# A change to a kernel

A Trainium2 kernel in raw Bass. Each change is traced through the code before it is run; then its result is given, and at the end why.

## The inputs

From the reference program:

~~~python
kernel_name = 'mk_gnn_resnorm_d4_gnn_r16_6b7445'
~~~

The reference program's inputs, by name, type and shape:

~~~text
x: float32 [3125, 128]
src: int32 [103125]
dst: int32 [103125]
edge_attr_128: float32 [103125, 128]
edge_type_4: int32 [103125]
edge_weight: float32 [103125]
L0_gnn_social_weight: float32 [128, 128]
L1_gnn_W_et: float32 [4, 128, 128]
L1_gnn_b_et: float32 [4, 128]
L1_gnn_W_ih: float32 [384, 128]
L1_gnn_b_ih: float32 [384]
L1_gnn_W_hh: float32 [384, 128]
L1_gnn_b_hh: float32 [384]
L1_gnn_i_w: float32 [128, 256]
L1_gnn_i_b: float32 [128]
L1_gnn_j_w: float32 [128, 128]
L1_gnn_j_b: float32 [128]
L2_gnn_W1a: float32 [128, 128]
L2_gnn_b1a: float32 [128]
L2_gnn_W1b: float32 [128, 128]
L2_gnn_b1b: float32 [128]
L2_gnn_W2a: float32 [128, 128]
L2_gnn_b2a: float32 [128]
L2_gnn_W2b: float32 [128, 128]
L2_gnn_b2b: float32 [128]
L3_gnn_WA: float32 [128, 128]
L3_gnn_bA: float32 [128]
L3_gnn_WB: float32 [128, 128]
L3_gnn_bB: float32 [128]
L3_gnn_WC: float32 [128, 128]
L3_gnn_bC: float32 [128]
L3_gnn_WE: float32 [128, 128]
L3_gnn_bE: float32 [128]
L3_gnn_Wres: float32 [128, 128]
L3_gnn_bres: float32 [128]
~~~

## The kernel

This version passes the check below. Parts that the changes do not touch are left out, as marked.

~~~python
from contextlib import ExitStack
import numpy as np
import concourse.bass as bass
from concourse import mybir
F32 = mybir.dt.float32
I32 = mybir.dt.int32
BF16 = mybir.dt.bfloat16
F16 = mybir.dt.float16
ALU = mybir.AluOpType
ACT = mybir.ActivationFunctionType
AX = mybir.AxisListType
RMAX = bass.bass_isa.ReduceOp.max
N, D, E, K = 3125, 128, 103125, 4
P = 128
TN = 125
NT = N // TN
W = 34
# ... lines 18 to 20 left out
RING = W // 2
NCH = 8
CH = 392
NP = NCH * CH
# ... lines 25 to 27 left out
PRE_LAG, MUL_LAG, S_LAG = 2, 3, 5
# ... lines 29 to 125 left out
OHR = 17
assert NB_S % OHR == 0
def sort_phase(nc, g, sem):
# ... lines 129 to 134 left out
    oh = g.S1[:, 0:NT * W // 2].bitcast(BF16).rearrange("p (b w) -> p b w", w=W)
# ... lines 136 to 142 left out
    with nc.Block() as block:
# ... lines 144 to 167 left out
            def transpose_meta(gi):
                pe.wait_ge(raw_in, (gi + 1) * 64)
                pe.wait_ge(conv_done, gi + 2)
                pe.transpose(g.ps[:, 5, 0:3 * W], g.raww[0:3 * W, :], g.ident[0:3 * W, 0:3 * W])
                pe.transpose(g.ps[:, 6, 0:3 * W], g.meta[0:3 * W, :], g.ident[0:3 * W, 0:3 * W]).then_inc(metaT_done, 1)
# ... lines 173 to 185 left out
        def _(dve):
# ... lines 187 to 225 left out
            def body(gi, finish):
# ... lines 227 to 235 left out
                link(dve.scalar_tensor_tensor(out=f["dc"], in0=m_dst, scalar=wnode[:, bass.ds(gi, 1)], in1=f["mask"],
                                              op0=ALU.add, op1=ALU.mult))
# ... lines 238 to 307 left out
NGR = -(-NBL // 4)
TAKE = 20
RGR = 4
def before_reuse(gr):
    if gr >= RGR:
        return gr - RGR + 1
    last = max(x for x in range(NGR) if x % RGR == gr)
# ... lines 315 to 328 left out
def dense_weighted_phase(nc, g, sem):
# ... lines 330 to 338 left out
    with nc.Block() as block:
# ... lines 340 to 348 left out
        def _(dve):
            with on_path(g, dve, "dense"):
# ... lines 351 to 366 left out
                def body(dt, finish):
                    src, dst, weight = window_tables(dve, g, dt, finish, (g.t_src, g.t_dst, g.t_w), made, copied)
                    for t in range(NB_S):
                        for gr in range(NGR):
                            if t == 8 * gr + TAKE:
                                take(dt, gr)
                            if finish and t + NB_S == 8 * gr + TAKE:
                                take(dt - 1, gr)
                        u = t % OHR
                        if t % 3 == 0:
                            dve.wait_ge(slots_used, dt * NB_S + t + 3)
                        dve.tensor_scalar(ohd[:, u, 0:TN], g.iotaf[:, 0:TN], dst[:, t:t + 1], None, ALU.is_equal)
                        dve.tensor_scalar(ohs[:, u, 0:TN], g.iotaf[:, 0:TN], src[:, t:t + 1], weight[:, t:t + 1],
                                          ALU.is_equal, ALU.mult).then_inc(made, 1)
                def last():
                    for gr in range(NGR):
                        if 8 * gr + TAKE >= NB_S:
                            take(NT - 1, gr)
                over_windows(dve, body, last)
        @block.tensor
        def _(pe):
            with on_path(g, pe, "dense"):
# ... lines 389 to 397 left out
                def body(dt, finish):
                    for b in range(NBL):
                        gr, c = b // 4, b % 4
                        if c == 0:
                            pe.wait_ge(mat_done, dt * NGR + before_reuse(gr) + MC)
                        ts = range(2 * b, min(2 * b + 2, NB_S))
                        pe.wait_ge(made, dt * NB_S + ts[-1] + 1)
                        for t in ts:
                            pe.matmul(g.ps[0:TN, gr % RGR, c * TN:(c + 1) * TN], ohd[:, t % OHR, 0:TN],
                                      ohs[:, t % OHR, 0:TN], start=(t == ts[0]), stop=(t == ts[-1])
                                      ).then_inc(slots_used, 1)
                        if c == 1 and gr:
                            times_x(dt, gr - 1)
                        elif c == 1 and finish:
                            times_x(dt - 1, NGR - 1)
# ... lines 413 to 468 left out
def dense_typed_phase(nc, g, sem):
    made, slots_used, mat_done, agg_done, sums_out, a_ps, chain, copied = (
        sem(s) for s in ("made", "slots_used", "mat_done", "agg_done", "sums_out", "a_ps", "chain", "copied"))
    KT = K * TN
# ... lines 473 to 480 left out
    sums, deg, degt = (t[:, :, :].rearrange("p u f -> p (u f)") for t in (g.msg, g.sig, g.pre))
    sums, deg, degt = sums[:, 0:KT], deg[:, 0:KT], degt[:, 0:TN]
# ... lines 483 to 491 left out
    with nc.Block() as block:
# ... lines 493 to 505 left out
        def _(dve):
            with on_path(g, dve, "dense"):
                dve.sem_inc(sums_out, 2)
                def take_sums(dt):
                    dve.wait_ge(agg_done, dt * NBL + NBL + 2)
                    dve.tensor_scalar(deg, g.ps[:, 4, 0:KT], 1.0, None, ALU.mult)
                    dve.tensor_scalar(sums, g.ps[:, 3, 0:KT], 1.0, None, ALU.mult).then_inc(sums_out, 1)
                    dve.wait_ge(sums_out, dt + 3)
                    dve.tensor_reduce(degt, deg.rearrange("p (k n) -> p n k", k=K), AX.X, ALU.add).then_inc(chain, 1)
                    dve.wait_ge(chain, dt * 2 + 1)
                    dve.tensor_scalar(g.rdeg[:, bass.ds(dt * TN, TN)], degt, 1.0, None, ALU.mult)
# ... lines 517 to 522 left out
                def body(dt, finish):
                    src, code = window_tables(dve, g, dt, finish, (g.t_src, g.t_code), made, copied)
                    for t in range(NB_S):
                        if finish and t == SUMS_AT:
                            take_sums(dt - 1)
                        if finish and t == ACC_AT:
                            finish_sums(dt - 1)
                        u = t % OHR
                        if t % 3 == 0:
                            dve.wait_ge(slots_used, dt * NB_S + t + 3)
                        dve.tensor_scalar(ohs[:, u, 0:TN], g.iotah[:, 0:TN], src[:, t:t + 1], None, ALU.is_equal)
                        dve.tensor_scalar(ohk[u][:, 0:KT], g.iotah[:, 0:KT], code[:, t:t + 1], None, ALU.is_equal
                                          ).then_inc(made, 1)
                def last():
                    take_sums(NT - 1)
                    finish_sums(NT - 1)
                over_windows(dve, body, last)
        @block.tensor
        def _(pe):
            with on_path(g, pe, "dense"):
                pe.sem_inc(slots_used, OHR)
                def aggregate(dt, b):
# ... lines 545 to 548 left out
                    for i, p in enumerate(parts[0:2]):
                        rows = part_tile(p, b) if b < NT else p[0:TN, bass.ds(dt * D, D)]
# ... lines 551 to 562 left out
                def body(dt, finish):
                    for b in range(NBL):
                        pe.wait_ge(mat_done, reuse(dt, b, 3))
                        ts = range(2 * b, min(2 * b + 2, NB_S))
                        pe.wait_ge(made, dt * NB_S + ts[-1] + 1)
                        for t in ts:
                            pe.matmul(g.ps[0:TN, b % 3, 0:KT], ohs[:, t % OHR, 0:TN], ohk[t % OHR][:, 0:KT],
                                      start=(t == ts[0]), stop=(t == ts[-1])).then_inc(slots_used, 1)
                        if b >= LAG:
                            aggregate(dt, b - LAG)
                        elif finish:
                            aggregate(dt - 1, NBL + b - LAG)
                        if finish and b == FINAL_AT:
                            types(dt - 1)
                def last():
                    for b in range(NBL - LAG, NBL):
                        aggregate(NT - 1, b)
                    types(NT - 1)
                over_windows(pe, body, last)
        @block.scalar
        def _(act):
            with on_path(g, act, "dense"):
# ... lines 585 to 588 left out
                with act.Fori(0, NT) as dt:
                    for b in range(NBL):
# ... lines 591 to 594 left out
                        act.activation(mat(b), g.ps[0:TN, b % 3, 0:KT], ACT.Copy).then_inc(mat_done, 1)
def dense_typed_stored_phase(nc, g, sem):
    KT = K * TN
# ... lines 598 to 604 left out
    ps = g.ps[:, :, :].rearrange("p b f -> p (b f)")
# ... lines 606 to 611 left out
    def bank_of(eng, dt):
        par = dt % 2 if isinstance(dt, int) else eng.snap(dt % 2)
        return ps[:, bass.ds(par * 512, KT)]
    with nc.Block() as block:
# ... lines 616 to 626 left out
        def _(pe):
            with on_path(g, pe, "dense"):
# ... lines 629 to 636 left out
                def body(dt, finish):
                    pe.wait_ge(sums_out, dt + 1)
                    to = bank_of(pe, dt)
                    for j, piece in enumerate(pieces):
                        pe.wait_ge(mats_in[j], dt * 16 + 16)
                        for b in range(*first_block[j:j + 2]):
                            for k, p in enumerate(parts[0:2]):
                                rows = part_tile(p, b) if b < NT else p[0:TN, bass.ds(dt * D, D)]
                                u = b - first_block[j]
                                mm = pe.matmul(to, rows, piece[0:TN, u * KT:(u + 1) * KT],
                                               start=(b == 0 and k == 0), stop=(b == NBL - 1 and k == 1))
                            if finish and b == TYPES_AT:
                                types(dt - 1)
                        mm.then_inc(agg_done, 1)
                over_windows(pe, body, lambda: types(NT - 1))
        @block.vector
        def _(dve):
            with on_path(g, dve, "dense"):
                dve.sem_inc(sums_out, 2)
                dve.sem_inc(a_taken)
                with dve.Fori(0, NT) as dt:
# ... lines 658 to 661 left out
                    dve.tensor_tensor(g.acc[:, at], g.ps[:, 5, 0:TN], bias[:, at], ALU.add).then_inc(a_taken, 1)
def whole_window(words):
    return words.bitcast(BF16)
def dense_plain_phase(nc, g, sem):
# ... lines 666 to 669 left out
    oh = [t.bitcast(BF16).rearrange("p (u f) -> p u f", u=OHR)
# ... lines 671 to 673 left out
    ps = g.ps[:, :, :].rearrange("p b f -> p (b f)")
    def bank_of(eng, dt):
        par = dt % 2 if isinstance(dt, int) else eng.snap(dt % 2)
        return ps[:, bass.ds(par * 512 + 2048, TN)]
    with nc.Block() as block:
# ... lines 679 to 689 left out
        def _(dve):
            with on_path(g, dve, "dense"):
                dve.sem_inc(sums_out, 2)
                def take_sums(dt):
                    dve.wait_ge(agg_done, dt * NGR + NGR + GC)
                    dve.tensor_scalar(g.acc[:, bass.ds(dt * TN, TN)], bank_of(dve, dt), 1.0, None, ALU.mult
                                      ).then_inc(sums_out, 1)
                def body(dt, finish):
                    src, dst = window_tables(dve, g, dt, finish, (g.t_src, g.t_dst), made, copied)
                    for t in range(NB_S):
                        if finish and t == TAKE:
                            take_sums(dt - 1)
                        u = t % OHR
                        if t % 3 == 0:
                            dve.wait_ge(slots_used, dt * NB_S + t + 3)
                        dve.tensor_scalar(oh[0][:, u, 0:TN], g.iotah[:, 0:TN], src[:, t:t + 1], None, ALU.is_equal)
                        dve.tensor_scalar(oh[1][:, u, 0:TN], g.iotah[:, 0:TN], dst[:, t:t + 1], None, ALU.is_equal
                                          ).then_inc(made, 1)
                over_windows(dve, body, lambda: take_sums(NT - 1))
        @block.tensor
        def _(pe):
            with on_path(g, pe, "dense"):
                pe.sem_inc(slots_used, OHR)
                def aggregate(dt, gr, to):
# ... lines 714 to 716 left out
                    for b in range(4 * gr, min(4 * gr + 4, NBL)):
                        for i, p in enumerate(parts):
                            rows = part_tile(p, b) if b < NT else p[0:TN, bass.ds(dt * D, D)]
# ... lines 720 to 722 left out
                def body(dt, finish):
                    to = bank_of(pe, dt)
                    before = bank_of(pe, dt - 1) if finish else None
                    for b in range(NBL):
                        gr, c = b // 4, b % 4
                        if c == 0:
                            pe.wait_ge(mat_done, dt * NGR + before_reuse(gr) + MC)
                        ts = range(2 * b, min(2 * b + 2, NB_S))
                        pe.wait_ge(made, dt * NB_S + ts[-1] + 1)
                        for t in ts:
                            pe.matmul(g.ps[0:TN, gr % RGR, c * TN:(c + 1) * TN], oh[0][:, t % OHR, 0:TN],
                                      oh[1][:, t % OHR, 0:TN], start=(t == ts[0]), stop=(t == ts[-1])
                                      ).then_inc(slots_used, 1)
                        if c == 1 and gr:
                            aggregate(dt, gr - 1, to)
                        elif c == 1 and finish:
                            aggregate(dt - 1, NGR - 1, before)
# ... lines 740 to 755 left out
def dense_stored_phase(nc, g, sem):
    U = 5
# ... lines 758 to 761 left out
    rows, attr = g.rows[:, :, :].rearrange("p u f -> p (u f)"), g.attr[:, :, :].rearrange("p u f -> p (u f)")
    mats = [whole_window(t) for t in (rows[:, 0:n], rows[:, n:2 * n], attr[:, 0:n], attr[:, n:2 * n], g.C[:, 0:n])]
    with nc.Block() as block:
# ... lines 765 to 774 left out
        def _(pe):
            with on_path(g, pe, "dense"):
                pe.sem_inc(agg_done, U)
                with pe.Fori(0, NT // U) as i:
                    for u in range(U):
                        pe.wait_ge(mats_in[u], i * 16 + 16)
                        pe.wait_ge(sums_out, i * U + u + 1)
                        for b in range(NBL):
                            for k, p in enumerate(parts):
                                rows = part_tile(p, b) if b < NT else p[0:TN, bass.ds(i * U * D + u * D, D)]
                                mm = pe.matmul(g.ps[:, u, 0:TN], rows, mats[u][0:TN, b * TN:(b + 1) * TN],
# ... lines 786 to 788 left out
        def _(dve):
            with on_path(g, dve, "dense"):
                dve.sem_inc(sums_out, U)
                with dve.Fori(0, NT // U) as i:
                    for u in range(U):
                        dve.wait_ge(agg_done, i * U + u + 1 + U)
                        dve.tensor_scalar(g.acc[:, bass.ds(i * U * TN + u * TN, TN)], g.ps[:, u, 0:TN], 1.0, None,
                                          ALU.mult).then_inc(sums_out, 1)
ET = -(-E // P)
SG, SR = 26, 13
NB, BW = 7, 448
assert ET % SG == 0 and SG % SR == 0 and NB * BW == NP
def scatter_phase(nc, g, sem):
    edges_in, made, idx_now, turn, rows_used, split_done, onehot_done, tile_added, chain, taken, zeroed, zeros_added = (
        sem(s) for s in ("edges_in", "made", "idx_now", "turn", "rows_used", "split_done", "onehot_done",
                         "tile_added", "chain", "taken", "zeroed", "zeros_added"))
# ... lines 805 to 808 left out
    oh = [t[:, 0:NP // 2].bitcast(BF16) for t in (g.S1, g.S2)]
    h1, h2, h3 = (g.attr[:, 0, k * P:(k + 1) * P].bitcast(BF16).rearrange("p (u f) -> p u f", u=2) for k in range(3))
    rest = g.attr[:, 0, 3 * P:5 * P].rearrange("p (u f) -> p u f", u=2)
    zero = g.attr[:, 0, 5 * P:5 * P + BW // 2].bitcast(BF16)
    with nc.Block() as block:
# ... lines 814 to 820 left out
        def _(pool):
            with on_path(g, pool, "general"):
                pool.iota(nodes, [[1, NP]], base=0, channel_multiplier=0,
                          allow_small_or_imprecise_dtypes=True).then_inc(made, 1)
                pool.wait_ge(edges_in, 48)
                with pool.Fori(0, ET // SG) as i:
                    for h in range(SG // SR):
                        pool.wait_ge(rows_used, i * SG + h * SR + 1)
                        pool.sem_inc(turn)
                        pool.tensor_copy(g.gnow[:, h * SR:(h + 1) * SR], dst_i[:, bass.ds(i * SG + h * SR, SR)]).then_inc(idx_now, 1)
                        pool.wait_ge(idx_now, i * 2 + h + 1)
                        pool.sem_inc(turn)
                        for u in range(SR):
                            pool.wait_ge(rows_used, i * SG + h * SR + u + 2)
                            pool.sem_inc(turn)
                            pool.indirect_dma_start(g.rows[:, u, 0:D], None, g.x,
                                                    bass.IndirectOffsetOnAxis(g.gnow[:, h * SR + u:h * SR + u + 1], 0)
                                                    ).then_inc(g.rows_in[u], 16)
        @block.vector
        def _(dve):
            with on_path(g, dve, "general"):
                dve.sem_inc(rows_used, SR + 1)
# ... lines 843 to 847 left out
                with dve.Fori(0, ET // SG) as i:
                    for u in range(SG):
# ... lines 850 to 852 left out
                        dve.wait_ge(tile_added, t + 1)
                        dve.tensor_scalar(oh[b], nodes, src_f[:, bass.ds(t, 1)], None, ALU.is_equal
                                          ).then_inc(onehot_done, 1)
                        dve.wait_ge(g.rows_in[u % SR], (i * 2 + u // SR + 1) * 16)
                        row = g.rows[:, u % SR, 0:D]
# ... lines 858 to 867 left out
                for c in range(NB):
                    dve.tensor_copy(g.acc[:, c * BW:(c + 1) * BW], g.ps[:, c, 0:BW]).then_inc(taken, 1)
        @block.tensor
        def _(pe):
            with on_path(g, pe, "general"):
                pe.sem_inc(tile_added, 2)
# ... lines 874 to 876 left out
                with pe.Fori(0, ET // SG) as i:
                    for u in range(SG):
                        t = i * SG + u
                        b = u % 2
                        pe.wait_ge(onehot_done, t + 1)
                        pe.wait_ge(split_done, t + 1)
                        for part in (h1, h2, h3):
                            for c in range(NB):
                                mm = pe.matmul(g.ps[:, c, 0:BW], part[:, b, :], oh[b][:, c * BW:(c + 1) * BW],
                                               start=False, stop=False, skip_group_check=True)
                        mm.then_inc(tile_added, 1)
                for c in range(NB):
                    mm = pe.matmul(g.ps[:, c, 0:BW], zero[:, 0:P], zero, start=False, stop=True, skip_group_check=True)
                mm.then_inc(zeros_added, 1)
def edge_phase(nc, g, sem, kind, table, width, before, deg=False):
    L1, L3 = kind == "L1", kind == "L3"
    raw_in, conv_done, metaT_done, idx_done = sem("raw_in"), sem("conv_done"), sem("metaT_done"), sem("idx_done")
    rows_in = g.rows_in
    attr_in = [sem(f"attr_in{i}") for i in range(2)]
    idx_now, sp_turn = sem("idx_now"), sem("sp_turn")
    turn, tile_added, onehot_done, acc_done, chain = (
        sem("turn"), sem("tile_added"), sem("onehot_done"), sem("acc_done"), sem("chain"))
    ohT_ps, ohT_done, edge_ps, pre_ps, pre_done, sig_done, msg_done = (
        sem("ohT_ps"), sem("ohT_done"), sem("edge_ps"), sem("pre_ps"), sem("pre_done"), sem("sig_done"),
        sem("msg_done"))
# ... lines 902 to 909 stand in the diff
    wstart = g.wstart[:, :, :].rearrange("p a b -> p (a b)")
    wfirst = g.wfirst[:, :, :].rearrange("p a b -> p (a b)")
    wnode = g.wnode[:, :, :].rearrange("p a b -> p (a b)")
    with nc.Block() as block:
        @block.sync
        def _(sp):
            with on_path(g, sp, "both" if L3 else "general"):
                rounds, _ = rounds_of(sp)
                def load_meta(gi, at):
                    def win(t):
                        return t[bass.ds(at, WIN)].rearrange("(w p) -> w p", p=P)
                    sp.wait_ge(conv_done, gi + 1)
# ... lines 922 to 926 left out
                with sp.Fori(0, rounds * NT) as gi:
                    at = sp.value_load(wstart[0:1, bass.ds(gi, 1)], min_val=0, max_val=E - WIN)
                    load_meta(gi, at)
                    if L3:
                        for half in range(2):
                            sp.wait_ge(edge_ps, gi * W + half * RING + 1)
                            sp.sem_inc(sp_turn)
                            sp.dma_start(g.attr[:, half, :],
                                         g.d_attrT[:, bass.ds(at + half * RING * P, RING * P)]).then_inc(attr_in[half], 16)
                last = sp.snap(rounds * NT)
                at = sp.value_load(wstart[0:1, bass.ds(last, 1)], min_val=0, max_val=E - WIN)
                load_meta(last, at)
        @block.gpsimd
        def _(pool):
            with on_path(g, pool, "both" if L3 else "general"):
                rounds, _ = rounds_of(pool)
                groups = [0, 4, 8, 12, RING, RING + 4, RING + 8, RING + 12, W]
                with pool.Fori(0, rounds * NT) as gi:
                    par = pool.snap((gi % 2) * W)
                    pool.wait_ge(idx_done, gi + 1)
                    pool.sem_inc(turn)
                    for a, b in zip(groups, groups[1:]):
                        pool.wait_ge(rows_done, gi * W + b + 1)
                        pool.sem_inc(turn)
                        if a % RING == 0:
                            half = a // RING
                            pool.tensor_copy(g.gnow[:, a:a + RING], g.gidx[:, bass.ds(par + a, RING)]).then_inc(idx_now, 1)
                            pool.wait_ge(idx_now, gi * 2 + half + 1)
                            pool.sem_inc(turn)
                        for w in range(a, b):
                            pool.indirect_dma_start(g.rows[:, w % RING, 0:width], None, table,
                                                    bass.IndirectOffsetOnAxis(g.gnow[:, w:w + 1], 0)
                                                    ).then_inc(rows_in[w % RING], 16)
        @block.tensor
        def _(pe):
            with on_path(g, pe, "both" if L3 else "general"):
                rounds, slow_rounds = rounds_of(pe)
                base = pe.snap(slow_rounds * (NT * 2 * 16 * before))
                scattered = pe.snap(pe.value_load(g.path[0:1, 0:1], min_val=0, max_val=1) * (ET // SR * 16))
                def transpose_meta(gi):
                    pe.wait_ge(conv_done, gi + 2)
                    pe.transpose(g.ps[:, 6, 0:n_meta * W], g.meta[0:n_meta * W, :],
# ... lines 969 to 975 stand in the diff
                                       start=(w == 0), stop=(w == W - 1))
                    mm.then_inc(tile_added, 1)
                pe.sem_inc(metaT_done)
                pe.sem_inc(edge_ps, CR)
# ... lines 980 to 1016 stand in the diff
                rounds, slow_rounds = rounds_of(dve)
                base = dve.snap(slow_rounds * (NT * 2 * 16 * before))
                scattered = dve.snap(dve.value_load(g.path[0:1, 0:1], min_val=0, max_val=1) * (ET // SR * 16))
                links = 4 if L1 else 3
                def prepare(gi):
                    made = [0]
                    def link(ins):
                        made[0] += 1
                        ins.then_inc(chain, 1)
                        dve.wait_ge(chain, gi * links + made[0])
                    par = dve.snap((gi % 2) * W)
                    ints = 3 * W if L1 else 2 * W
                    dve.wait_ge(raw_in, (gi + 1) * 16 * n_meta)
                    dve.tensor_copy(g.meta[0:ints, :], g.rawi[0:ints, :]).then_inc(conv_done, 1)
                    link(dve.tensor_scalar(g.mask[:, :], g.eidx[:, :], wfirst[:, bass.ds(gi, 1)], None, ALU.is_ge))
                    dve.wait_ge(metaT_done, gi + 2)
                    m = g.ps[:, 6, :]
                    link(dve.scalar_tensor_tensor(out=g.dcol[:, bass.ds(par, W)], in0=m[:, 0:W],
                                                  scalar=wnode[:, bass.ds(gi, 1)], in1=g.mask[:, :],
                                                  op0=ALU.add, op1=ALU.mult))
                    if L1:
                        link(dve.tensor_scalar(g.tmpw[:, :], m[:, 2 * W:3 * W], float(N), None, ALU.mult))
                        link(dve.tensor_tensor(g.gidx[:, bass.ds(par, W)], g.tmpw[:, :], m[:, W:2 * W], ALU.add))
                    else:
                        link(dve.tensor_scalar(g.gidx[:, bass.ds(par, W)], m[:, W:2 * W], 1.0, None, ALU.mult))
                    assert made[0] == links
                    dve.sem_inc(idx_done)
                dve.sem_inc(conv_done)
                dve.sem_inc(acc_done)
                dve.sem_inc(pre_done, 2)
                dve.sem_inc(msg_done, CR)
# ... lines 1048 to 1085 stand in the diff
                if not L3:
                    return
# ... lines 1088 to 1105 stand in the diff
        sem(f"row_out{u}") for u in range(TU)]
    sp_turn = sem("sp_turn")
    MD = M - D if cpart else M
    with nc.Block() as block:
        @block.vector
        def _(dve):
            with on_path(g, dve, "general" if general else "both"):
                dve.sem_inc(rows_done, TU + 1)
                with dve.Fori(0, NT // TU) as i:
                    for u in range(TU):
                        dve.wait_ge(row_ps, i * TU + u + 1)
                        dve.tensor_scalar(g.lt[:, u, :], feats[:, bass.ds(i * TU * TN + u * TN, TN)], 1.0, None,
                                          ALU.mult).then_inc(tile_copied, 1)
                    for u in range(TU):
                        dve.wait_ge(row_ps, i * TU + u + 1 + TU)
                        dve.wait_ge(row_out[u], i * 16 + 1)
                        if cpart:
                            dve.tensor_tensor(g.C[0:TN, bass.ds(i * TU * D + u * D, D)], g.ps[0:TN, u, MD:M],
# ... lines 1124 to 1127 left out
        def _(pe):
            with on_path(g, pe, "general" if general else "both"):
                pe.sem_inc(row_ps, TU)
                with pe.Fori(0, NT // TU) as i:
# ... lines 1132 to 1136 left out
        def _(sp):
            with on_path(g, sp, "general" if general else "both"):
                for u in range(TU):
                    sp.sem_inc(row_out[u])
                with sp.Fori(0, NT // TU) as i:
# ... lines 1142 to 1189 left out
def first_node_phase(nc, g, sem):
    y_ps, h_done = sem("y_ps"), sem("h_done")
    norm = Norm(g, sem)
    with nc.Block() as block:
        @block.tensor
        def _(pe):
            for c in range(NCH):
                pe.matmul(bank(g, c), g.wt("w0"), cols(g.acc, c), start=True, stop=True).then_inc(y_ps, 1)
# ... lines 1198 to 1206 left out
        def _(act):
            norm.scalar(act)
            for c in range(NCH):
                act.wait_ge(norm.x_done, c + 1)
                act.activation(cols(g.H, c), cols(g.X, c), ACT.Copy).then_inc(h_done, 1)
def gru_phase(nc, g, sem):
    bias_done, gates_ps, r_done, z_done, rn_done, pre_done, n_done, diff_done, prod_done, h_done = (
        sem(s) for s in ("gru_bias", "gates_ps", "r_done", "z_done", "rn_done", "npre_done", "n_done", "diff_done",
                         "prod_done", "h_done"))
    with nc.Block() as block:
        @block.tensor
        def _(pe):
            for c in range(NCH):
                b = 4 * (c % 2)
                if c >= 2:
                    pe.wait_ge(z_done, c - 1)
                    pe.wait_ge(pre_done, c - 1)
                for k, (wi, wh) in enumerate((("ih_r", "hh_r"), ("ih_z", "hh_z"))):
                    pe.matmul(bank(g, b + k), g.wt(wi), cols(g.acc, c), start=True, stop=False)
                    pe.matmul(bank(g, b + k), g.wt(wh), cols(g.H, c), start=False, stop=True)
                pe.matmul(bank(g, b + 2), g.wt("ih_n"), cols(g.acc, c), start=True, stop=True)
                pe.matmul(bank(g, b + 3), g.wt("hh_n"), cols(g.H, c), start=True, stop=True).then_inc(gates_ps, 1)
        @block.scalar
        def _(act):
            act.wait_ge(bias_done, 2)
            for c in range(NCH + 1):
                if c < NCH:
                    b = 4 * (c % 2)
                    act.wait_ge(gates_ps, c + 1)
                    act.activation(cols(g.S1, c), bank(g, b), ACT.Sigmoid, bias=g.bsum[:, 0:1]).then_inc(r_done, 1)
                    act.activation(cols(g.S2, c), bank(g, b + 1), ACT.Sigmoid, bias=g.bsum[:, 1:2]).then_inc(z_done, 1)
                if c:
                    act.wait_ge(pre_done, c)
                    act.activation(cols(g.S3, c - 1), cols(g.S3, c - 1), ACT.Tanh).then_inc(n_done, 1)
        @block.vector
        def _(dve):
            dve.tensor_tensor(g.bsum[:, 0:1], g.bt("bih_r"), g.bt("bhh_r"), ALU.add).then_inc(bias_done, 1)
            dve.tensor_tensor(g.bsum[:, 1:2], g.bt("bih_z"), g.bt("bhh_z"), ALU.add).then_inc(bias_done, 1)
            for c in range(NCH + 1):
                if c < NCH:
# ... lines 1247 to 1251 left out
                    dve.scalar_tensor_tensor(out=cols(g.S3, c), in0=bank(g, b + 2), scalar=g.bt("bih_n"),
                                             in1=cols(g.S1, c), op0=ALU.add, op1=ALU.add).then_inc(pre_done, 1)
# ... lines 1254 to 1262 left out
def gate_phase(nc, g, sem):
    out_ps, gate_done, prod_done = sem("out_ps"), sem("gate_done"), sem("prod_done")
    norm = Norm(g, sem)
    with nc.Block() as block:
        @block.tensor
        def _(pe):
            for c in range(NCH):
# ... lines 1270 to 1274 left out
                pe.matmul(bank(g, b + 1), g.wt("jw"), cols(g.H, c), start=True, stop=True).then_inc(out_ps, 1)
# ... lines 1276 to 1278 left out
        def _(act):
            for c in range(NCH):
                act.wait_ge(out_ps, c + 1)
                act.activation(cols(g.S1, c), bank(g, 2 * (c % 4)), ACT.Sigmoid, bias=g.bt("ib")).then_inc(gate_done, 1)
# ... lines 1283 to 1292 left out
def gin_phase(nc, g, sem, first):
# ... lines 1294 to 1298 left out
    with nc.Block() as block:
        @block.tensor
        def _(pe):
            for c in range(NCH):
                pe.wait_ge(in_done, c + 1)
                pe.matmul(bank(g, c), g.wt(wa), cols(g.S1, c), start=True, stop=True).then_inc(a_ps, 1)
            for c in range(NCH):
                pe.wait_ge(a_done, c + 1)
                pe.matmul(bank(g, c), g.wt(wb), cols(g.S2, c), start=True, stop=True).then_inc(b_ps, 1)
# ... lines 1308 to 1320 left out
        def _(dve):
            if first:
                for c in range(NCH):
                    dve.tensor_scalar(cols(g.rdeg, c), cols(g.rdeg, c), 1.0, None, ALU.max).then_inc(deg_max, 1)
                for c in range(NCH):
                    dve.wait_ge(deg_max, c + 1)
                    dve.reciprocal(cols(g.rdeg, c), cols(g.rdeg, c)).then_inc(deg_done, 1)
            for c in range(NCH):
                if first:
                    dve.wait_ge(deg_done, c + 1)
                dve.tensor_tensor(cols(g.S1, c), cols(g.acc, c), cols(g.rdeg, c), ALU.mult).then_inc(mean_done, 1)
# ... lines 1332 to 1338 left out
def last_node_phase(nc, g, sem):
    res_ps, sum_done, relu_done, stored = sem("res_ps"), sem("sum_done"), sem("relu_done"), sem("stored")
    norm = Norm(g, sem)
    with nc.Block() as block:
        @block.tensor
        def _(pe):
            for c in range(NCH):
                pe.matmul(bank(g, c), g.wt("wres"), cols(g.X, c), start=True, stop=True).then_inc(res_ps, 1)
# ... lines 1347 to 1354 left out
        def _(dve):
            for c in range(NCH):
                dve.wait_ge(res_ps, c + 1)
                dve.tensor_tensor(cols(g.S1, c), cols(g.acc, c), bank(g, c), ALU.add).then_inc(sum_done, 1)
# ... lines 1359 to 1367 left out
def build(nc, d, out):
    g = Shared()
    with ExitStack() as ctx:
        def sb(name, shape, dt=F32):
            return ctx.enter_context(nc.sbuf_tensor(name, shape, dt))
# ... lines 1373 to 1381 left out
        g.X, g.H, g.acc, g.rdeg = sb("X", [P, NP]), sb("H", [P, NP]), sb("acc", [P, NP]), sb("rdeg", [P, NP])
        g.S1, g.S2, g.S3 = sb("S1", [P, NP]), sb("S2", [P, NP]), sb("S3", [P, NP])
        g.w, g.b, g.brow = sb("w", [P, len(WNAMES) * D]), sb("b", [P, len(BNAMES)]), sb("brow", [P, len(RNAMES) * D])
        g.wt = lambda n: g.w[:, WNAMES.index(n) * D:(WNAMES.index(n) + 1) * D]
        g.bt = lambda n: g.b[:, BNAMES.index(n):BNAMES.index(n) + 1]
        g.bsum, g.epst = sb("bsum", [P, 2]), sb("epst", [P, 1])
        g.ident, g.ones, g.onesd = sb("ident", [P, P]), sb("ones", [P, P]), sb("onesd", [P, P])
        g.iota1, g.eidx = sb("iota1", [P, TN]), sb("eidx", [P, W])
        shape = [P, RMAXN + 1, NT]
        g.wstart, g.wfirst, g.wnode = sb("wstart", shape, I32), sb("wfirst", shape), sb("wnode", shape)
        g.rounds = sb("rounds", [P, 1], I32)
        g.rawi, g.meta, g.mask, g.tmpw = sb("rawi", [P, P], I32), sb("meta", [P, P]), sb("mask", [P, W]), sb("tmpw", [P, W])
        g.dcol, g.gidx = sb("dcol", [P, 2 * W]), sb("gidx", [P, 2 * W], I32)
        g.gnow = sb("gnow", [P, W], I32)
        g.rows, g.oh, g.ohT = sb("rows", [P, RING, 2 * D]), sb("oh", [P, RING, TN]), sb("ohT", [P, 2, P])
        g.attr, g.C = sb("attr", [P, 2, RING * P]), sb("C", [P, NT * D])
        g.pre, g.sig, g.msg = sb("pre", [P, 4, D]), sb("sig", [P, 4, D]), sb("msg", [P, 4, D])
# ... lines 1399 to 1410 left out
        g.diff, g.before, g.nbefore = sb("diff", [P, P]), sb("before", [P, P]), sb("nbefore", [P, P])
# ... lines 1412 to 1417 left out
        g.ps = ctx.enter_context(nc.psum_tensor("ps", [P, 8, 512], F32))
        g.rows_in = [ctx.enter_context(nc.semaphore(f"rows_in{i}")) for i in range(RING)]
# ... lines 1420 to 1460 left out
        edge_phase(nc, g, sem, "L3", t_gated, 2 * D, 5)
        sem.clear()
        last_node_phase(nc, g, sem)
def kernel(**inputs):
# ... lines 1465 to 1476 left out
    rows = [a["L1_gnn_b_et"].reshape(-1), np.zeros(D, np.float32)] + [a[f"L3_gnn_b{n}"] for n in ("A", "B", "C", "E")]
# ... lines 1478 to 1493 left out
~~~

## The check

Each version is built for the chip and then run in the instruction-level simulator with its race detector on. The run must end, and the outputs must be finite and agree with the reference within bounds. A version can fail by a data race, a semaphore race, a deadlock, NaN or inf, wrong values, a read of memory that it has not written, or a refusal by the build. The simulator fills memory that was never written with NaN and refuses most reads of bytes that still belong to an earlier tile. The race detector takes semaphore waits and drains, with what follows from them, as order. Queue order serves between TensorE's matmuls and transposes, except in the row-tile case below; on another engine it does not order a compute instruction's write after an earlier compute instruction's read, whatever the distance. It also counts as data races, when nothing orders them, two engines on one PSUM bank and 32-partition quadrant, reads included; two matmuls from different row tiles of one tiling mode into one bank and quadrant; and two Pool instructions in which different Q7 cores both read or both write the same 16 partitions, the cores being counted from each operand's start partition. A wait on an engine's compute instruction covers its earlier compute instructions. Most reads of SBUF or PSUM bytes last written under another tensor's name are refused, padding included.

## Change 1, to the kernel above

~~~diff
--- before.py
+++ after.py
@@ -902,8 +902,20 @@
     CR = RING + 1
     n_meta = 3 if L1 else 2
     rows_done = msg_done if L3 else tile_added
-    def old(w, ring):
-        return w - ring + 1 if w >= ring else 0
+    def old(w, ring, carry):
+        if w >= ring:
+            return w - ring + 1
+        return max(t for t in range(W) if t % ring == w) + 1 - W if carry else 0
+    def windows(eng, rounds, body, last):
+        with eng.Fori(0, rounds) as r:
+            if not L3:
+                with eng.Fori(0, NT) as dt:
+                    body(eng.snap(r * NT + dt), dt, False)
+                return
+            body(eng.snap(r * NT), 0, False)
+            with eng.Fori(1, NT) as dt:
+                body(eng.snap(r * NT + dt), dt, True)
+            last(eng.snap(r * NT + NT))
     def rounds_of(eng):
         return (eng.value_load(g.rounds[0:1, 0:1], min_val=1, max_val=RMAXN),
                 eng.value_load(g.path[0:1, 2:3], min_val=0, max_val=RMAXN))
@@ -969,7 +981,7 @@
                                  g.ident[0:n_meta * W, 0:n_meta * W]).then_inc(metaT_done, 1)
                 def add_up(gi, w, rows):
                     if w == 0:
-                        pe.wait_ge(acc_done, gi + 1)
+                        pe.wait_ge(acc_done, gi + 2)
                     mm = pe.matmul(g.ps[:, 0, 0:TN], rows, g.oh[:, w % RING, :], start=(w == 0), stop=(w == W - 1))
                     if deg:
                         mm = pe.matmul(g.ps[:, 1, 0:TN], g.ones[:, :], g.oh[:, w % RING, :],
@@ -980,37 +992,45 @@
                 pe.sem_inc(tile_added, CR)
                 pe.sem_inc(pre_ps, 2)
                 transpose_meta(0)
-                with pe.Fori(0, rounds) as r:
-                    with pe.Fori(0, NT) as dt:
-                        gi = pe.snap(r * NT + dt)
-                        for w in range(W + (S_LAG if L3 else 0)):
-                            if w == W // 2 - 1:
-                                transpose_meta(gi + 1)
-                            if not L3:
-                                pe.wait_ge(onehot_done, gi * W + w + 1)
-                                pe.wait_ge(rows_in[w % RING], (gi * 2 + w // RING + 1) * 16 + base + (scattered if w % RING < SR else 0))
-                                add_up(gi, w, g.rows[:, w % RING, 0:D])
-                                continue
-                            if w < W:
-                                pe.wait_ge(onehot_done, gi * W + w + 1)
-                                pe.wait_ge(ohT_done, gi * W + w + 1)
-                                pe.transpose(g.ps[0:TN, 2 + w % 2, 0:P], g.oh[:, w % RING, :],
-                                             g.ident[:, :]).then_inc(ohT_ps, 1)
-                                if w % RING == 0:
-                                    pe.wait_ge(attr_in[w // RING], (gi + 1) * 16)
-                                pe.wait_ge(pre_done, gi * W + w + 1)
-                                pe.matmul(g.ps[:, 4 + w % 2, 0:D],
-                                          g.attr[:, w // RING, (w % RING) * P:(w % RING + 1) * P],
-                                          g.wt("we"), start=True, stop=False).then_inc(edge_ps, 1)
-                            if 1 <= w <= W:
-                                u = w - 1
-                                pe.wait_ge(ohT_done, gi * W + u + 3)
-                                pe.matmul(g.ps[:, 4 + u % 2, 0:D], g.ohT[0:TN, u % 2, :],
-                                          g.C[0:TN, bass.ds(dt * D, D)], start=False, stop=True).then_inc(pre_ps, 1)
-                            if w >= S_LAG:
-                                u = w - S_LAG
-                                pe.wait_ge(msg_done, gi * W + u + 1 + CR)
-                                add_up(gi, u, g.msg[:, u % 4, :])
+                def add_destinations(gi, dt, u):
+                    pe.wait_ge(ohT_done, gi * W + u + 3)
+                    pe.matmul(g.ps[:, 4 + u % 2, 0:D], g.ohT[0:TN, u % 2, :],
+                              g.C[0:TN, bass.ds(dt * D, D)], start=False, stop=True).then_inc(pre_ps, 1)
+                def add_messages(gi, u):
+                    pe.wait_ge(msg_done, gi * W + u + 1 + CR)
+                    add_up(gi, u, g.msg[:, u % 4, :])
+                def body(gi, dt, carry):
+                    for w in range(W):
+                        if w == W // 2 - 1:
+                            transpose_meta(gi + 1)
+                        if not L3:
+                            pe.wait_ge(onehot_done, gi * W + w + 1)
+                            pe.wait_ge(rows_in[w % RING], (gi * 2 + w // RING + 1) * 16 + base + (scattered if w % RING < SR else 0))
+                            add_up(gi, w, g.rows[:, w % RING, 0:D])
+                            continue
+                        pe.wait_ge(onehot_done, gi * W + w + 1)
+                        pe.wait_ge(ohT_done, gi * W + w + 1)
+                        pe.transpose(g.ps[0:TN, 2 + w % 2, 0:P], g.oh[:, w % RING, :],
+                                     g.ident[:, :]).then_inc(ohT_ps, 1)
+                        if w % RING == 0:
+                            pe.wait_ge(attr_in[w // RING], (gi + 1) * 16)
+                        pe.wait_ge(pre_done, gi * W + w + 1)
+                        pe.matmul(g.ps[:, 4 + w % 2, 0:D],
+                                  g.attr[:, w // RING, (w % RING) * P:(w % RING + 1) * P],
+                                  g.wt("we"), start=True, stop=False).then_inc(edge_ps, 1)
+                        if w >= 1:
+                            add_destinations(gi, dt, w - 1)
+                        elif carry:
+                            add_destinations(gi - 1, dt - 1, W - 1)
+                        if w >= S_LAG:
+                            add_messages(gi, w - S_LAG)
+                        elif carry:
+                            add_messages(gi - 1, W + w - S_LAG)
+                def last(end):
+                    add_destinations(end - 1, NT - 1, W - 1)
+                    for u in range(W - S_LAG, W):
+                        add_messages(end - 1, u)
+                windows(pe, rounds, body, last)
         @block.vector
         def _(dve):
             with on_path(g, dve, "both" if L3 else "general"):
@@ -1048,38 +1068,55 @@
                 dve.memset(g.acc[:, :], 0.0).then_inc(acc_done, 1)
                 dve.wait_ge(acc_done, 2)
                 prepare(0)
-                with dve.Fori(0, rounds) as r:
-                    with dve.Fori(0, NT) as dt:
-                        gi = dve.snap(r * NT + dt)
-                        par = dve.snap((gi % 2) * W)
-                        for w in range(W + (MUL_LAG if L3 else 0)):
-                            if w == W // 2 - 1:
-                                prepare(gi + 1)
-                            if w < W:
-                                dve.wait_ge(tile_added, gi * W + w + 2)
-                                dc = g.dcol[:, bass.ds(par + w, 1)]
-                                dve.tensor_scalar(g.oh[:, w % RING, :], g.iota1[:, :], dc, None, ALU.is_equal
-                                                  ).then_inc(onehot_done, 1)
-                            if L3 and PRE_LAG <= w < W + PRE_LAG:
-                                u = w - PRE_LAG
-                                dve.wait_ge(pre_ps, gi * W + u + 3)
-                                dve.wait_ge(rows_in[u % RING], (gi * 2 + u // RING + 1) * 16 + base + (scattered if u % RING < SR else 0))
-                                dve.wait_ge(sig_done, gi * W + old(u, 4) + 1)
-                                dve.tensor_tensor(g.pre[:, u % 4, :], g.ps[:, 4 + u % 2, 0:D], g.rows[:, u % RING, 0:D],
-                                                  ALU.add).then_inc(pre_done, 1)
-                            if L3 and w >= MUL_LAG:
-                                u = w - MUL_LAG
-                                dve.wait_ge(sig_done, gi * W + u + 2)
-                                dve.wait_ge(tile_added, gi * W + old(u, 4) + CR)
-                                dve.tensor_tensor(g.msg[:, u % 4, :], g.sig[:, u % 4, :], g.rows[:, u % RING, D:2 * D],
-                                                  ALU.mult).then_inc(msg_done, 1)
-                        dve.wait_ge(tile_added, gi * W + W + CR)
-                        dve.wait_ge(acc_done, gi + 2)
-                        a = g.acc[:, bass.ds(dt * TN, TN)]
-                        if deg:
-                            q = g.rdeg[:, bass.ds(dt * TN, TN)]
-                            dve.tensor_tensor(q, q, g.ps[:, 1, 0:TN], ALU.add)
-                        dve.tensor_tensor(a, a, g.ps[:, 0, 0:TN], ALU.add).then_inc(acc_done, 1)
+                def add_sources(gi, u, carry):
+                    dve.wait_ge(pre_ps, gi * W + u + 3)
+                    dve.wait_ge(rows_in[u % RING], (gi * 2 + u // RING + 1) * 16 + base + (scattered if u % RING < SR else 0))
+                    dve.wait_ge(sig_done, gi * W + old(u, 4, carry) + 1)
+                    dve.tensor_tensor(g.pre[:, u % 4, :], g.ps[:, 4 + u % 2, 0:D], g.rows[:, u % RING, 0:D],
+                                      ALU.add).then_inc(pre_done, 1)
+                def gate_sources(gi, u, carry):
+                    dve.wait_ge(sig_done, gi * W + u + 2)
+                    dve.wait_ge(tile_added, gi * W + old(u, 4, carry) + CR)
+                    dve.tensor_tensor(g.msg[:, u % 4, :], g.sig[:, u % 4, :], g.rows[:, u % RING, D:2 * D],
+                                      ALU.mult).then_inc(msg_done, 1)
+                def take_sums(gi, dt):
+                    dve.wait_ge(tile_added, gi * W + W + CR)
+                    dve.wait_ge(acc_done, gi + 2)
+                    a = g.acc[:, bass.ds(dt * TN, TN)]
+                    if deg:
+                        q = g.rdeg[:, bass.ds(dt * TN, TN)]
+                        dve.tensor_tensor(q, q, g.ps[:, 1, 0:TN], ALU.add)
+                    dve.tensor_tensor(a, a, g.ps[:, 0, 0:TN], ALU.add).then_inc(acc_done, 1)
+                def body(gi, dt, carry):
+                    par = dve.snap((gi % 2) * W)
+                    for w in range(W):
+                        if w == W // 2 - 1:
+                            prepare(gi + 1)
+                        dve.wait_ge(tile_added, gi * W + w + 2)
+                        dc = g.dcol[:, bass.ds(par + w, 1)]
+                        dve.tensor_scalar(g.oh[:, w % RING, :], g.iota1[:, :], dc, None, ALU.is_equal
+                                          ).then_inc(onehot_done, 1)
+                        if not L3:
+                            continue
+                        if w >= PRE_LAG:
+                            add_sources(gi, w - PRE_LAG, carry)
+                        elif carry:
+                            add_sources(gi - 1, W + w - PRE_LAG, True)
+                        if w >= MUL_LAG:
+                            gate_sources(gi, w - MUL_LAG, carry)
+                        elif carry:
+                            gate_sources(gi - 1, W + w - MUL_LAG, True)
+                        if carry and w == S_LAG:
+                            take_sums(gi - 1, dt - 1)
+                    if not L3:
+                        take_sums(gi, dt)
+                def last(end):
+                    for w in range(W, W + MUL_LAG):
+                        if w < W + PRE_LAG:
+                            add_sources(end - 1, w - PRE_LAG, True)
+                        gate_sources(end - 1, w - MUL_LAG, True)
+                    take_sums(end - 1, NT - 1)
+                windows(dve, rounds, body, last)
         @block.scalar
         def _(act):
             with on_path(g, act, "both" if L3 else "general"):
@@ -1088,18 +1125,24 @@
                 rounds, _ = rounds_of(act)
                 act.sem_inc(ohT_done, 2)
                 act.sem_inc(sig_done)
-                with act.Fori(0, rounds * NT) as gi:
-                    for w in range(W + PRE_LAG):
-                        if w < W:
-                            act.wait_ge(pre_ps, gi * W + w + 1)
-                            act.wait_ge(ohT_ps, gi * W + w + 1)
-                            act.activation(g.ohT[0:TN, w % 2, :], g.ps[0:TN, 2 + w % 2, 0:P], ACT.Copy
-                                           ).then_inc(ohT_done, 1)
+                def gate(gi, u, carry):
+                    act.wait_ge(msg_done, gi * W + old(u, 4, carry) + CR)
+                    act.wait_ge(pre_done, gi * W + u + 3)
+                    act.activation(g.sig[:, u % 4, :], g.pre[:, u % 4, :], ACT.Sigmoid).then_inc(sig_done, 1)
+                def body(gi, dt, carry):
+                    for w in range(W):
+                        act.wait_ge(pre_ps, gi * W + w + 1)
+                        act.wait_ge(ohT_ps, gi * W + w + 1)
+                        act.activation(g.ohT[0:TN, w % 2, :], g.ps[0:TN, 2 + w % 2, 0:P], ACT.Copy
+                                       ).then_inc(ohT_done, 1)
                         if w >= PRE_LAG:
-                            u = w - PRE_LAG
-                            act.wait_ge(msg_done, gi * W + old(u, 4) + CR)
-                            act.wait_ge(pre_done, gi * W + u + 3)
-                            act.activation(g.sig[:, u % 4, :], g.pre[:, u % 4, :], ACT.Sigmoid).then_inc(sig_done, 1)
+                            gate(gi, w - PRE_LAG, carry)
+                        elif carry:
+                            gate(gi - 1, W + w - PRE_LAG, True)
+                def last(end):
+                    for u in range(W - PRE_LAG, W):
+                        gate(end - 1, u, True)
+                windows(act, rounds, body, last)
 TU = 5
 def table_phase(nc, g, sem, feats, rhs, bias, M, dest, cpart=False, general=True):
     tile_copied, row_ps, rows_done, row_out = sem("tile_copied"), sem("row_ps"), sem("rows_done"), [
~~~

### Trace

**Step 1, hunks in order.**
- Hunk 1: `old` gains `carry` and may return a negative count. New `windows` drives `body` and `last`; for L3 it peels the first window group of each round and carries the rest.
- Hunk 2: PE `add_up` waits `acc_done` at `gi + 2` instead of `gi + 1` (bank 0, and bank 1 with `deg`).
- Hunk 3: the PE loop drops its drain trips for L3. The tail of group gi-1 runs in trips 0 to 4 of group gi. It touches banks 0, 2 to 5, `ohT`, `C`, `msg`, `oh`, `pre_ps`, `tile_added`.
- Hunk 4: DVE likewise; `take_sums(gi - 1, dt - 1)` moves to trip `S_LAG`. It touches `pre`, `msg`, `rows`, `acc`, `rdeg`.
- Hunk 5: ACT likewise; `gate` tails are carried. It touches `sig`, `pre`, `ohT`.

**Step 2, `old`.** W = 34, ring 4, carry: u=0 gives t=32, so -1; u=1 gives t=33, so 0; u=2 gives t=30, so -3; u=3 gives t=31, so -2. Since 34 % 4 = 2, windows 32 and 33 hold slots 0 and 1, then the next group's 0 and 1 take them again after only two windows. Is this covered? `sig_done` starts at 1. `add_sources(gi,0)` waits gi*34-1+1, so gi*34-1 sigmoids, the last being window 32: exactly slot 0's reader. u=1 demands window 33. u=2 demands window 30. `msg_done` and `tile_added` start at CR = 18, so `gi * W + old + CR` demands the same windows. With carry False the value 0 demands all earlier windows, which is stronger. The slots are guarded.

**Step 3, `acc_done` values.** `sem_inc` gives 1 and the memset 2. `take_sums(j)` raises it to j+3. `add_up` at w=0 waits gi+2, that is memset for gi=0 and `take_sums(gi-1)` otherwise. Bank 0 is thus not restarted under the DVE read. With `deg`, the bank 1 read is an earlier DVE instruction than the incrementing add, and a wait covers earlier ones. `take_sums(gi-1)` itself waits (gi-1)+2, already met by `take_sums(gi-2)`. For L1 `take_sums(gi)` follows its own body, so PE's gi+1 group finds gi+3. No circle arises there.

**Step 4, does the carried head deadlock for gi ≥ 1?** DVE trip 0: one-hot 0, then `add_sources(gi-1,32)` with `pre_ps` at gi*34+1; that starts at 2, so window 32's destinations are needed, issued by PE in its previous trip 33. Then gate 31.
PE trip 0: one-hot 0, then `pre_done` gi*34+1 (start 2) needs window 32, which DVE trip 0 supplies. Then destinations 33 wait `ohT_done` gi*34+2, ACT's previous copy. Then message 29.
ACT trip 0: `pre_ps` gi*34+1 is met; copy 0, gate 32.
DVE trip 1: `add_sources(33)` needs PE trip 0; gate 32 needs ACT trip 0. ACT trip 1 gates 33 after DVE trip 1.
DVE trip 2: `add_sources(gi,0)` needs PE trip 1's destinations 0; gate 33 needs ACT trip 1. ACT trip 2 gates 0 after window 32's message, DVE trip 1.
No wait reaches forward so far.

**Step 5, trips 3 to 5.** DVE trip 3: `gate_sources(gi,0)` waits for window 32 to be added, which PE does in trip 3. Does PE trip 3 need anything after that gate? It needs one-hot 3 and `pre_done` for window 1, both earlier in DVE trip 3; destinations 2 need ACT copy 2, which needs PE trip 1 only plus transpose 2. `msg_done` for 32 came from DVE trip 1. Free.
DVE trip 4: gate 1 waits for window 33, added in PE trip 4; that needs one-hot 4 and window 2's pre, both earlier in DVE trip 4.
DVE trip 5: `take_sums(gi-1)` waits gi*34+18, all windows through 33, reached in PE trip 4. PE trip 5 then does `add_up(gi,0)` after `acc_done` gi+2. DVE trip 5 before `take_sums` needs destinations 3 (PE trip 4), sigmoid 2 (ACT trip 4) and window 30's add (PE trip 1). It runs on.

**Step 6, middle and last.** Trip 16: DVE `prepare(gi+1)` precedes one-hot 16; its copy raises `conv_done`, PE's `transpose_meta(gi + 1)` follows PE trip 15, which needs only DVE trip 15. The other `dcol` half was read by the one-hots of gi-1; trip 5's wait for all their adds orders those reads before the new write.
`last`: body ends with add 31, gate 30 on DVE; message 28 and destinations 32 on PE; gate 31 on ACT. DVE `last` does add 32, gate 31, add 33, gate 32, gate 33. PE does destinations 33 and messages 29 to 33. ACT gates 32 and 33. Every window occurs once. Gate 33 needs window 29 added, the first message in PE's `last`.

**Step 7, PSUM and `ohT`.** W is even, so bank 4 + w%2 alternates across the seam: window 33 is open in bank 5 when window 0 starts bank 4; `start=True` clears only its bank. Bank 5 restarts at window 1 after `pre_done` gi*34+2, window 33's DVE read. Destinations 33 read `ohT[1]`; ACT rewrites it for window 1 after `pre_ps` gi*34+2, which is that matmul. Bank 2's next transpose waits `ohT_done` gi*34+1, window 32's copy. No shared bank is unordered.

**Step 8, rings of 17.** `oh`: one-hot w waits `tile_added` gi*34+w+2, so windows through w-17 are added, across the seam too since 34 = 2*17. `rows`: Pool waits `msg_done` gi*34+b+1, so messages through b-18; group [0,4) does not need the carried tail, and group ending 17 needs window 33's message, from DVE trip 2. DVE first needs window 0's rows at trip 2, available by then. `attr` is guarded by `edge_ps`, whose order did not change. `gnow` rewriting at a=0 waits for 13 windows short of the seam, so all users of columns 0 to 16 are over.

**Step 9, builder side.** `C[..., (dt - 1) * D]` and `acc` at dt-1 have dt from 1, so offsets begin at 0. Negative constants appear only with gi ≥ 1: 34-2 is positive. `Fori(1, NT)` and extra snaps could strain registers; `over_windows` is left out, and the deciding lines are unseen. Operands keep their engines and shapes. L1 keeps `return` inside the loop contexts, a normal exit. Each semaphore still has one incrementing engine per counted stream.

**Step 10, weighing.** No fault was found. The riskiest access is the restart of bank 0 for group gi while the sums of gi-1 wait in it; `pe.wait_ge(acc_done, gi + 2)` closes it. The next riskiest, slot reuse after two windows, is closed by `old(u, 4, carry)`. The remaining doubt is register space in the build. The forecast is a pass.

Verdict before the run: it passes the check (chance of passing: 87 in 100).

### Result

The version passed the check.

## Why change 1 passed

A near version failed with a data race:

~~~text
PsumBankConflict: PSUM bank conflict (core 0): PE WRITE(ps) and the earlier DVE READ(ps) both use PSUM bank 0, partitions 0-31, and nothing orders them: the earlier instruction is DVE instruction #10225 and engine PE is only synchronized with DVE instructions through #10223.
Prior Instruction I-19044 : DVE TensorTensor out=[dt.float32@acc_set:R[DVE_tmp_19051][[3136, 128], [1, 125]]] in=[dt.float32@acc_set:R[DVE_tmp_19051][[3136, 128], [1, 125]], dt.float32@ps_set:[[4096, 128], [1, 125]]] op=AluOpType.add  update:S[acc_done]++1
[cut]
~~~

From that version to this one:

~~~diff
--- before.py
+++ after.py
@@ -982,5 +982,5 @@
                 def add_up(gi, w, rows):
                     if w == 0:
-                        pe.wait_ge(acc_done, gi + 1)
+                        pe.wait_ge(acc_done, gi + 2)
                     mm = pe.matmul(g.ps[:, 0, 0:TN], rows, g.oh[:, w % RING, :], start=(w == 0), stop=(w == W - 1))
                     if deg:
~~~

Bank 0 at the group seam could break most easily. In the earlier kernel DVE added the sums of group gi-1 into `acc` before one-hot 0 of group gi, so PE's `onehot_done` wait already covered that read; `acc_done` at `gi + 1` added nothing needed.

The change moves `take_sums(gi - 1, dt - 1)` to the end of DVE trip `S_LAG` = 5, while `add_up(gi, 0)` opens PE's bank 0 group in PE trip 5. PE's other waits there stop short of it: `onehot_done` reaches one-hot 5, `pre_done` window 3 and `msg_done` message 0, all issued before `take_sums` on DVE.

With `acc_done` at 1 from `sem_inc` and 2 after the memset, `take_sums(gi-1)` raises it to gi+2. The near version's `gi + 1` is met by `take_sums(gi-2)`, or by the memset for gi=1. Its message shows PE writing bank 0 against a DVE add, #10225, with PE synchronized only through #10223; #10223 is likely the `pre` add and the one between the `msg` multiply. `gi + 2` waits for the read itself. The rule, two engines on one bank and quadrant needing order, stands in the message and in the Trainium skill's PSUM page.

On a chip. No chip run of this version is shown, and a pass in the simulator leaves that open.

The trace in hindsight. The outcome and its cause were reached. Step 3 decided it: `acc_done` reaches j+3 after `take_sums(j)`, so `gi + 2` means the sums of gi-1 are out. Step 5 adds that PE trip 4 supplies gi*34+18, so the longer wait closes no circle. Missing is that `onehot_done` protected the bank before and no longer does. Step 9 left register strain open and noted that `over_windows` is left out; the pass settles that the build accepts the loops. The slot counts of step 2 recount correctly: -1, 0, -3, -2.

To carry over. When a PSUM read-out moves past the instructions that another engine's waits used to cover, recount the semaphore that guards the bank's next write: its value must include the read-out itself, not the one before.
